# A change to a kernel

A Trainium2 kernel in raw Bass. Each change is traced through the code before it is run; then its result is given, and at the end why.

## The inputs

From the reference program:

~~~python
kernel_name = 'mk_adj_resnorm_d2_adj_r2_12ec9a'
~~~

The reference program's inputs, by name, type and shape:

~~~text
x: float32 [4096, 128]
adj: float32 [4096, 4096]
L0_gnn_gcn_w: float32 [128, 128]
L0_gnn_gcn_b: float32 [128]
L0_gnn_ln_g: float32 [128]
L0_gnn_ln_b: float32 [128]
L0_gnn_w_in: float32 [128, 512]
L0_gnn_conv_w: float32 [256, 4]
L0_gnn_conv_b: float32 [256]
L0_gnn_w_xp: float32 [256, 40]
L0_gnn_w_dt: float32 [8, 256]
L0_gnn_b_dt: float32 [256]
L0_gnn_A_log: float32 [256, 16]
L0_gnn_D_skip: float32 [256]
L0_gnn_w_out: float32 [256, 128]
L1_gnn_x2: float32 [4096, 128]
L1_gnn_eps1: float32 [1]
L1_gnn_eps2: float32 [1]
L1_gnn_W1: float32 [3, 128, 128]
L1_gnn_b1: float32 [3, 128]
L1_gnn_W2: float32 [3, 128, 128]
L1_gnn_b2: float32 [3, 128]
L1_gnn_Wm: float32 [128, 256]
L1_gnn_bm: float32 [128]
~~~

## The kernel

This version passes the check below. Parts that the changes do not touch are left out, as marked.

~~~python
import concourse.bass as bass
from concourse import mybir
from contextlib import ExitStack
F32 = mybir.dt.float32
ALU = mybir.AluOpType
ACT = mybir.ActivationFunctionType
P = 128
N = 4096
D = 128
T = 512
NC = N // T
JT = T // P
G = 2
Q = 32
S = 16
R = 8
KC = 4
HALO = KC - 1
L = 3
NBLK = N // T
RING = 4
SLOTS = 4
SLOTS_C = 3
AHEAD = 2
KEEP = 5
EPS = 1e-5
PIECES = 2
STAGES = 4
MOVES_0 = 2
WARM, WARM_W = 2, 256
LOG_EXP = "natural_log_exp_and_others"
ROW_B = 16
ROW_DT = (0, 64)
XP = 64
XP_ROWS = 16 + 2 * S
PACK = {}
_at = 0
for _n, _w in (("gcn_w", D), ("w_in", 4 * P), ("w_xp", G * (R + 2 * S)), ("w_out", G * D),
               ("W1", L * D), ("W2", L * D), ("Wm", 2 * D),
               ("ln_g", 1), ("ln_b", 1), ("conv_w", G * KC), ("conv_b", G),
               ("D_skip", G), ("A_log", G * S), ("b1", L), ("b2", L)):
    PACK[_n] = (_at, _at + _w)
    _at += _w
PACK_W = _at
def row(what, n, columns):
    return [(what, n, m) for m in columns]
ALL = range(NBLK)
ONE, X, X2, X1, DOUBLE = ("x", "x2"), ("x",), ("x2",), ("x1",), ("x2", "x1")
def mixed(*lists):
    return [b for q in range(max(len(p) for p in lists)) for p in lists for b in p[q:q + 1]]
RAMP = row(X, 0, ALL)
FILL_BLOCKS = row(X, 1, ALL)
FILL = {"gcn": 12, "in_x": 7, "x_proj": 3, "dt": 10}
CHUNK_BLOCKS = [
    [(("x2", "x"), 2, 0)] + row(ONE, 2, ALL[1:]) + row(ONE, 3, ALL[:2]),
    row(ONE, 3, ALL[2:]) + row(ONE, 4, ALL[:4]),
    row(ONE, 4, ALL[4:]) + row(X, 5, ALL[:6]) + row(X1, 2, (0, 1)) + row(X, 5, (6, 7)) + row(X1, 3, (0, 1))
    + row(X, 6, (0,)),
    row(X, 6, (1,)) + row(X1, 4, (0, 1)) + mixed(row(X, 6, ALL[2:]), row(X2, 0, ALL[3:])) + row(DOUBLE, 0, ALL[:3]),
    row(X, 7, (0,)) + row(DOUBLE, 1, (0, 1)) + mixed(row(X, 7, ALL[1:]), row(X2, 1, ALL[4:])) + row(DOUBLE, 1, (2, 3)),
    row(DOUBLE, 5, ALL[:4]) + row(X2, 5, (5, 6)) + row(DOUBLE, 5, (4,)) + row(X2, 5, (7,))
    + row(X1, 2, (2, 3, 4)) + row(X1, 4, (2, 3, 4)) + row(X1, 3, (2, 3, 4)),
    row(DOUBLE, 6, (0,)) + row(X1, 7, (0, 1)) + row(DOUBLE, 6, ALL[1:5]) + row(X2, 6, (6, 7)) + row(DOUBLE, 6, (5,))
    + row(X1, 0, (3, 4, 5)) + row(X1, 1, (4, 5)),
    row(X2, 7, (0, 1)) + row(DOUBLE, 7, ALL[2:6]) + row(X2, 7, (7,)) + row(DOUBLE, 7, (6,))
    + row(X1, 2, (5, 6)) + row(X1, 3, (5, 6)) + row(X1, 4, (5, 6)),
]
AFTER_BLOCKS = row(X1, 0, (6,)) + row(X1, 1, (6,)) + row(X1, 6, (6,)) + row(X1, 5, (5, 6))
TAIL_BLOCKS = [b for n in range(NC) for b in row(X1, n, (NC - 1,))]
X2_ROWS = (2, 3, 4, 0, 1, 5, 6, 7)
X1_FIRST = (0, 1, 5, 6)
SUMS = [("two", 2, (0, 1)), ("two", 3, (0, 1)),
        ("two", 4, (0, 1)), ("two", 0, (0, 1, 2)),
# ... lines 74 to 79 left out
BANK = [bank for bank, _, _ in SUMS]
LOADS = RAMP + FILL_BLOCKS
FIRST = []
for _blocks in CHUNK_BLOCKS:
    FIRST.append(len(LOADS))
    LOADS = LOADS + _blocks
AFTER_AT = len(LOADS)
LOADS = LOADS + AFTER_BLOCKS
TAIL_AT = len(LOADS)
LOADS = LOADS + TAIL_BLOCKS
assert sorted((part, n, m) for what, n, m in LOADS for part in what) == sorted(
    (part, n, m) for part in ("x", "x1", "x2") for n in range(NC) for m in range(NBLK))
def chunk_blocks(c):
    return CHUNK_BLOCKS[c]
def block_steps(blk):
    return [(part, jt) for part in blk[0] for jt in range(JT)]
def blocks_with(part, n):
    return [i for i, blk in enumerate(LOADS) if part in blk[0] and blk[1] == n]
FIRST_OF = {(part, n): blocks_with(part, n)[0] for part in ("x", "x2") for n in range(NC)}
LAST_OF = {(part, n): blocks_with(part, n)[-1] for part in ("x", "x2") for n in range(NC)}
X2_DOUBLE = [n for n in X2_ROWS if LOADS[LAST_OF["x2", n]][0] == DOUBLE]
SUM_OF = {i: next(q for q, (_, n, ms) in enumerate(SUMS) if blk[1] == n and blk[2] in ms)
          for i, blk in enumerate(LOADS) if "x1" in blk[0]}
OPENS = [min(i for i in SUM_OF if SUM_OF[i] == q) for q in range(len(SUMS))]
CLOSES = [max(i for i in SUM_OF if SUM_OF[i] == q) for q in range(len(SUMS))]
assert CLOSES == sorted(CLOSES)
def sum_before(no):
    return max([q for q in range(no) if BANK[q] == BANK[no]], default=-1)
def origin(c):
    return 4
def mlps(c):
    if c == 0:
        return []
    if c < NC - 1:
        return [(c - 1, (25, 27, 29, 31))]
    return [(6, (6, 9, 12, 15)), (7, (22, 24, 26, 28))]
def chain_steps(c):
    table = {}
    def put(unit, half, name, n):
        table.setdefault((unit, half), []).append((name, n))
    put(0, 1, "z", c)
    if c:
        put(1, 1, "out", c - 1)
    for q, halves in mlps(c):
        for l, at in enumerate(halves):
            put(at // 2, at % 2, f"mlp{l}", q)
    if c + 1 < NC:
        at = tuple(2 * origin(c) + q for q in (-2, 4, 9, 12))
        for name, q in zip(("gcn", "in_x", "x_proj", "dt"), at):
            put(q // 2, q % 2, name, c + 1)
    return table
COST = {"z": 2, "out": 2, "in_x": 2}
def spread_blocks(c):
    table = chain_steps(c)
    blocks = range(FIRST[c], FIRST[c] + len(chunk_blocks(c)))
    parts = []
    for i in blocks:
        what, _, m = LOADS[i]
        if what == ONE and m == NBLK - 2:
            parts += [(b, q) for lo in (0, JT) for b in (i, i + 1) for q in range(lo, lo + JT)]
        elif what != ONE or m < NBLK - 2:
            parts += [(i, q) for q in range(len(block_steps(LOADS[i])))]
    assert sorted(parts) == [(i, q) for i in blocks for q in range(len(block_steps(LOADS[i])))]
    fixed = [sum(COST.get(name, 1) for name, _ in table.get((u, h), ())) for u in range(S) for h in range(2)]
    share = (len(parts) + sum(fixed)) / (2 * S)
    done, at, units = 0.0, 0, []
    for slot in range(2 * S):
        done += fixed[slot]
        segment = []
        while at < len(parts) and (done + 0.5 <= share * (slot + 1) or slot == 2 * S - 1):
            i, q = parts[at]
            if segment and segment[-1][0] == i:
                segment[-1] = (i, segment[-1][1], q + 1)
            else:
                segment.append((i, q, q + 1))
            done += 1
            at += 1
        units.append(segment)
    return [[units[2 * u], units[2 * u + 1]] for u in range(S)]
BLOCKS = [spread_blocks(c) for c in range(NC)]
def unit_of(i, q):
    return next(((c, u) for c in range(NC) for u in range(S) for h in range(2)
                 for b, lo, hi in BLOCKS[c][u][h] if b == i and lo <= q < hi), None)
UNIT_OF = {i: unit_of(i, len(block_steps(LOADS[i])) - 1) for i in range(FIRST[0], FIRST[-1] + len(chunk_blocks(NC - 1)))}
def rows_complete(n, part):
    i = LAST_OF[part, n]
    return unit_of(i, block_steps(LOADS[i]).index((part, JT - 1)))
def sums_added(c, unit):
    return sum(1 for i in CLOSES if i in UNIT_OF and UNIT_OF[i] < (c, unit))
def sums_here(c, unit):
    before = (c, unit - 1) if unit else (c - 1, S - 1)
    return [no for no, i in enumerate(CLOSES) if UNIT_OF.get(i) == before]
for _no, _i in enumerate(OPENS):
    if BANK[_no] == "two" and _i in UNIT_OF:
        _c, _u = unit_of(_i, block_steps(LOADS[_i]).index(("x1", 0)))
        assert UNIT_OF[CLOSES[_no]][0] == _c and (_c, _u) >= (_c, 1)
        assert _c == NC - 1 or UNIT_OF[CLOSES[_no]][1] < origin(_c) + 2 or _u > origin(_c) + 5
def two_layer_graph_kernel(nc, blocks, x_d, x2_d, pack_d, w_dt_d, eps1_d, eps2_d, bm_d, gb_d, rows_d, out_d):
    ctx = ExitStack()
    with ctx:
        def sb(name, shape, dt=F32):
            return ctx.enter_context(nc.sbuf_tensor(name, shape, dt))
        def pb(name, shape=(P, T)):
            return ctx.enter_context(nc.psum_tensor(name, list(shape), F32))
        def sem(name):
            return ctx.enter_context(nc.semaphore(name))
        x_s = sb("x_s", [P, N // P, D])
        x2_s = sb("x2_s", [P, N // P, D])
        ring = sb("ring", [P, RING, JT, T])
# ... lines 189 to 191 left out
        dtu = sb("dtu", [P, 2, G, T])
        gate = sb("gate", [P, G, T])
        y = sb("y", [P, 2, G, T])
        bh = sb("bh", [P, 3, G, T])
        prod = sb("prod", [P, 2, G, T])
        spread = sb("spread", [P, SLOTS, T])
# ... lines 198 to 205 left out
        dbc = sb("dbc", [P, T])
        mb = sb("mb", [P, 2, T])
        x1 = sb("x1", [P, KEEP, JT, D])
# ... lines 209 to 215 left out
        A = sb("A", [P, G, S])
# ... lines 217 to 228 left out
        def w(name):
            return pack[:, PACK[name][0]:PACK[name][1]]
# ... lines 231 to 239 left out
        hr4 = hr[:, :].rearrange("p (t n) -> p t n", t=JT)
        r4 = dbc[:, :].rearrange("p (t n) -> p t n", t=JT)
        p_x = pb("p_x")
        p_x2 = pb("p_x2")
        p_two = pb("p_two")
        p_dA = [pb("p_dA0"), pb("p_dA1")]
        p_h = pb("p_h", (P, G, T))
        p_m = pb("p_m")
        p_m4 = p_m[:, :].rearrange("p (t n) -> p t n", t=JT)
        gb_tiles = gb[:, :].rearrange("p (t n) -> p t n", t=1).to_broadcast([P, JT, D])
        bm_tiles = bm[:, :].rearrange("p (t n) -> p t n", t=1).to_broadcast([P, JT, D])
        def both(row):
            return row.rearrange("p (g t) -> p g t", g=1).to_broadcast([P, G, T])
        s_pack, s_wdt, s_consts_in = sem("s_pack"), sem("s_wdt"), sem("s_consts_in")
        s_xs = [sem(f"s_xs{i}") for i in range(NBLK)]
        s_x2s = [sem(f"s_x2s{i}") for i in range(NBLK)]
        s_zero, s_A, s_idle = sem("s_zero"), sem("s_A"), sem("s_idle")
        s_wx3, s_scales, s_one_row = (sem(n) for n in ("s_wx3", "s_scales", "s_one_row"))
        s_bxzp, s_win, s_bias = (sem(n) for n in ("s_bxzp", "s_win", "s_bias"))
        s_tile = [sem(f"s_tile{i}") for i in range(PIECES * JT)]
        s_blk = [sem(f"s_blk{i}") for i in range(RING)]
        s_blk_used = sem("s_blk_used")
        s_rows, s_dA = sem("s_rows"), sem("s_dA")
        s_spread = [sem(f"s_spread{i}") for i in range(SLOTS)]
        s_spread_C = [sem(f"s_spread_C{i}") for i in range(SLOTS_C)]
        s_bmul, s_scan, s_cmul = sem("s_bmul"), sem("s_scan"), sem("s_cmul")
        s_state, s_acc = sem("s_state"), sem("s_acc")
        s_px, s_px2, s_ax, s_ax2 = (sem(n) for n in ("s_px", "s_px2", "s_ax", "s_ax2"))
        s_h0, s_gcn, s_gb, s_relu, s_hst, s_hrs, s_norm, s_turn, s_h = (sem(n) for n in (
            "s_h0", "s_gcn", "s_gb", "s_relu", "s_hst", "s_hrs", "s_norm", "s_turn", "s_h"))
        s_xc, s_halo, s_xcopy, s_xcv, s_tap, s_conv, s_u = (sem(n) for n in (
            "s_xc", "s_halo", "s_xcopy", "s_xcv", "s_tap", "s_conv", "s_u"))
        s_z, s_zcopy, s_gate = sem("s_z"), sem("s_zcopy"), sem("s_gate")
        s_dbcp, s_xpart, s_xsum, s_dbc = (sem(n) for n in ("s_dbcp", "s_xpart", "s_xsum", "s_dbc"))
        s_dtp, s_abs, s_sp, s_dtsum, s_dt, s_dtu, s_yinit = (sem(n) for n in (
            "s_dtp", "s_abs", "s_sp", "s_dtsum", "s_dt", "s_dtu", "s_yinit"))
        s_ysum, s_yg, s_o, s_r, s_stats, s_rv, s_shift, s_x1 = (sem(n) for n in (
            "s_ysum", "s_yg", "s_o", "s_r", "s_stats", "s_rv", "s_shift", "s_x1"))
        s_mm2, s_mr2, s_res0, s_res1, s_two_add = (sem(n) for n in ("s_mm2", "s_mr2", "s_res0", "s_res1", "s_two_add"))
        s_l, s_f, s_mg, s_fr, s_fst, s_fv, s_fin, s_fin_dve = (sem(n) for n in (
            "s_l", "s_f", "s_mg", "s_fr", "s_fst", "s_fv", "s_fin", "s_fin_dve"))
        s_out = [sem(f"s_out{i}") for i in range(STAGES)]
        def wait(eng, s, value):
            if value > 0:
                eng.wait_ge(s, value)
        def filled(i):
            return s_blk[i % RING], 16 * (i // RING + (i % RING >= PIECES))
        def sum_bank(no):
            return {"two": p_two, "x": p_x, "x2": p_x2}[BANK[no]]
        def stage(k):
            return dtu[:, k % STAGES // 2, k % 2, :].rearrange("p (t n) -> p t n", t=JT)
        def last_r(k):
            return prod[:, k % 4 // 2, k % 2, :].rearrange("p (t n) -> p t n", t=JT)
        def fcount(k, l):
            done = 0
            for t in range(NC + 5):
                for ll in (2, 1, 0):
                    kk = t - 1 - ll
                    if 0 <= kk < NC:
                        done += 1
                        if (kk, ll) == (k, l):
                            return done
            return 0
        def normalise(eng, k, tiles, part, s_done):
            if k >= STAGES:
                eng.wait_ge(s_out[k % STAGES], 16 * (k // STAGES))
            eng.wait_ge(s_fv, 2 * part + 2)
            for q in tiles:
                last = eng.tensor_scalar(stage(k)[:, q, :], last_r(k)[:, q, :], mv[:, k % 4, q, 0:1],
                                         rstd[:, k % 4, q:q + 1], ALU.subtract, ALU.mult)
            last.then_inc(s_done, 1)
        def end_parts(k):
            if not 0 <= k < NC:
                return []
            if k < NC - 1:
                return [(k, slice(0, JT))]
            return [(k, slice(0, JT // 2)), (k + 1, slice(JT // 2, JT))]
        def sums_of_y(i):
            return (S - 1) * (i // S) + min(i % S + 1, S - 1) if i >= 0 else 0
        def layer_bank(l):
            return (p_dA[0][:, :], p_dA[1][:, :], p_h[:, 0, :])[l]
        def merge_bank(part):
            return (p_h[:, 1, :], p_m[:, :])[part % 2].rearrange("p (t n) -> p t n", t=JT)
        block = ctx.enter_context(nc.Block())
        @block.sync
        def _(sp_):
            def load(i):
                _, n, m = LOADS[i]
                wait(sp_, s_blk_used, i - RING + 1)
                sp_.dma_start(ring[:, i % RING, :, :], blocks[n, m]).then_inc(s_blk[i % RING], 16)
            for i in range(PIECES):
                for jt in range(JT):
                    sp_.dma_start(ring[:, i, jt, :], blocks[0, i, :, jt]).then_inc(s_tile[JT * i + jt], 16)
            for k in range(PIECES, NBLK):
                load(k)
            for row in ROW_DT:
                sp_.dma_start(w_dt[row:row + R + 1, :], w_dt_d).then_inc(s_wdt, 16)
            sp_.dma_start(scale1[:, :], eps1_d).then_inc(s_consts_in, 16)
            sp_.dma_start(scale2[:, :], eps2_d).then_inc(s_consts_in, 16)
# ... lines 339 to 359 left out
        def _(pe):
            def first(i, part, jt):
                _, n, m = LOADS[i]
                bank, tiles, s_taken, taken = ((p_x, x_s, s_ax, n) if part == "x" else
                                               (p_x2, x2_s, s_ax2, X2_ROWS.index(n)))
                opens = jt == 0 and i == FIRST_OF[part, n]
                closes = jt == JT - 1 and i == LAST_OF[part, n]
                if opens:
                    wait(pe, s_taken, taken)
                if part == "x2" and jt == 0 and i < FIRST[1]:
                    pe.wait_ge(s_x2s[m], 16)
                return pe.matmul(bank[:, :], tiles[:, JT * m + jt, :], ring[:, i % RING, jt, :],
                                 start=opens, stop=closes)
            def second(i, jt, chunk, unit):
# ... lines 374 to 379 left out
                if opens:
# ... lines 381 to 385 left out
                    else:
                        pe.wait_ge(s_zcopy, G * (chunk + 1))
                        if unit > origin(chunk) and chunk + 1 < NC:
                            pe.wait_ge(s_dtu, G * (chunk + 1) + 1)
                return pe.matmul(sum_bank(no)[:, :], x1[:, m % KEEP, jt, :], ring[:, i % RING, jt, :],
                                 start=opens, stop=closes)
            def block_part(i, lo, hi, chunk=NC - 1, unit=S):
                steps = block_steps(LOADS[i])
                if lo == 0 and i >= PIECES:
                    pe.wait_ge(*filled(i))
                for q in range(lo, hi):
                    part, jt = steps[q]
                    last = second(i, jt, chunk, unit) if part == "x1" else first(i, part, jt)
                    if q == len(steps) - 1:
                        last.then_inc(s_blk_used, 1)
                    elif part in ("x", "x2") and jt == JT - 1 and i == LAST_OF[part, LOADS[i][1]]:
                        last.then_inc(s_px if part == "x" else s_px2, 1)
            def adjacency(c, unit, half):
                for i, lo, hi in BLOCKS[c][unit][half]:
                    block_part(i, lo, hi, c, unit)
            def step(name, n):
                if name == "gcn":
# ... lines 408 to 412 left out
                    for t in range(JT):
                        last = pe.matmul(p_m4[:, t, :], ax[:, n % 2, P * t:P * (t + 1)], gcn_w, start=True, stop=True)
                    last.then_inc(s_gcn, 1)
                elif name == "in_x":
                    pe.wait_ge(s_h, n + 1)
                    if n == 0:
                        pe.wait_ge(s_h0, 1)
                        pe.wait_ge(s_win, 1)
                    pe.matmul(p_m[:, :], w_in[:, 0:P], hr[:, :], start=True, stop=True).then_inc(s_xc, 1)
                    wait(pe, s_zcopy, G * n)
                    if n >= 1:
                        pe.wait_ge(s_two_add, 1 + sums_added(n - 1, origin(n - 1) + 2))
                    pe.matmul(p_two[:, :], w_in[:, P:2 * P], hr[:, :], start=True, stop=True).then_inc(s_xc, 1)
                elif name == "z":
                    pe.wait_ge(s_dtu, G * (n + 1))
                    wait(pe, s_res0, n - 1)
                    pe.matmul(p_m[:, :], w_in[:, P * G:P * (G + 1)], hr[:, :], start=True, stop=True).then_inc(s_z, 1)
                    pe.wait_ge(s_two_add, 1 + sums_added(n, 0))
                    pe.matmul(p_two[:, :], w_in[:, P * (G + 1):P * (G + 2)], hr[:, :],
                              start=True, stop=True).then_inc(s_z, 1)
                elif name == "x_proj":
                    pe.wait_ge(s_u, G * (n + 1))
# ... lines 435 to 437 left out
                elif name == "dt":
                    pe.wait_ge(s_dbc, n + 1)
                    for g, bank in ((1, p_two), (0, p_m)):
                        rows = slice(ROW_DT[g], ROW_DT[g] + R + 1)
                        pe.matmul(bank[:, :], w_dt[rows, P * g:P * (g + 1)], dbc[rows, :],
                                  start=True, stop=True).then_inc(s_dtp, 1)
                elif name == "out":
                    pe.wait_ge(s_yg, n + 1)
# ... lines 446 to 454 left out
                elif name == "mlp0":
                    pe.wait_ge(s_ax2, n + 1)
                    if n < 6:
                        pe.wait_ge(s_dtu, G * (n + 3))
                    elif n == 6:
                        pe.wait_ge(s_r, NC - 1)
                    else:
                        pe.wait_ge(s_res0, n)
                    pe.matmul(p_m[:, :], W2[:, 0, :], ax2[:, n % 2, :], start=True, stop=True).then_inc(s_mm2, 1)
                elif name in ("mlp1", "mlp2"):
                    l = int(name[3])
                    pe.wait_ge(s_mr2, L * n + l)
                    pe.matmul(p_m[:, :], W2[:, l, :], mb[:, (l - 1) % 2, :], start=True, stop=True).then_inc(s_mm2, 1)
                elif name == "mlp3":
                    pe.wait_ge(s_mr2, L * n + L)
                    for t in range(JT):
                        last = pe.matmul(p_m4[:, t, :], mb[:, 0, P * t:P * (t + 1)], Wm[:, 1, :],
                                         start=True, stop=True)
                    last.then_inc(s_mm2, 1)
            pe.wait_ge(s_idle, 1)
            for _ in range(WARM):
                pe.matmul(p_m[:, 0:WARM_W], sq[:, 0:P], sq[:, 0:WARM_W], start=True, stop=True)
            for k in range(NBLK):
                if k:
                    pe.wait_ge(s_xs[k], 16)
                if k < PIECES:
                    for jt in range(JT):
                        pe.wait_ge(s_tile[JT * k + jt], 32 if k == 0 and jt < 2 else 16)
                        block_part(k, jt, jt + 1)
                else:
                    block_part(k, 0, JT)
            pe.wait_ge(s_pack, 16)
            for q in range(2 * G):
                last = pe.matmul(p_h[:, 1, q:q + 1], w_in[:, P * q:P * (q + 1)], w("ln_b"), start=True, stop=True)
            last.then_inc(s_bxzp, 1)
            pe.wait_ge(s_wx3, 1)
            pe.wait_ge(s_wdt, 32)
            tile = 0
            for name in ("gcn", "in_x", "x_proj", "dt"):
                step(name, 0)
                for _ in range(FILL.get(name, 0)):
                    block_part(NBLK + tile // JT, tile % JT, tile % JT + 1)
                    tile += 1
            assert tile == JT * len(FILL_BLOCKS)
            for c in range(NC):
                table = chain_steps(c)
                for unit in range(S):
                    for half in range(2):
                        for name, n in table.get((unit, half), ()):
                            step(name, n)
                        adjacency(c, unit, half)
            block_part(AFTER_AT, 0, JT)
            step("out", NC - 1)
            for i in range(AFTER_AT + 1, TAIL_AT):
                block_part(i, 0, JT)
            for t in range(NC + 5):
                if t < NC:
                    block_part(TAIL_AT + t, 0, JT)
                if 0 <= t - 4 < NC:
                    k = t - 4
                    pe.wait_ge(s_f, fcount(k, 2))
                    for part, tiles in end_parts(k):
                        wait(pe, s_fr, part - 1)
                        for jt in range(JT)[tiles]:
                            last = pe.matmul(merge_bank(part)[:, jt, :], sq[:, P * jt:P * (jt + 1)], Wm[:, 0, :],
                                             start=True, stop=True)
                        last.then_inc(s_mg, 1)
                for l, src in ((2, ax[:, 1, :]), (1, hr[:, :]), (0, None)):
                    k = t - 1 - l
                    if 0 <= k < NC:
# ... lines 525 to 527 left out
                        else:
                            pe.wait_ge(s_two_add, SUM_OF[TAIL_AT + k] + 2)
                            wait(pe, s_f, fcount(k - 1, 0))
                            moving = acc2[:, T * k:T * (k + 1)]
                        pe.matmul(layer_bank(l), W1[:, l, :], moving, start=True, stop=True).then_inc(s_l, 1)
        @block.scalar
        def _(act):
            def decay(c, unit):
                i = S * c + unit
                if unit == 0:
                    act.wait_ge(s_dt, G * (c + 1))
                for g in range(G):
                    wait(act, s_scan, G * (i - 1) + g + 1)
                    act.activation(p_dA[g][:, :], dt_[:, c % 2, g, :], ACT.Exp,
                                   scale=A[:, g, unit:unit + 1]).then_inc(s_dA, 1)
            def spread_row(i):
                c, unit = i // S, i % S
                if unit == 0:
                    act.wait_ge(s_rows, 16 * (c + 1))
                wait(act, s_bmul, i - SLOTS + 1)
                act.dma_start(spread[:, i % SLOTS, :],
                              rows_d[c % 2, unit:unit + 1, :].to_broadcast([P, T])).then_inc(s_spread[i % SLOTS], 16)
            def spread_row_C(i):
                c, unit = i // S, i % S
                if unit == 0:
                    act.wait_ge(s_rows, 16 * (c + 1))
                wait(act, s_cmul, i - SLOTS_C + 1)
                act.dma_start(spread_C[:, i % SLOTS_C, :], rows_d[c % 2, S + unit:S + unit + 1, :].to_broadcast([P, T])
                              ).then_inc(s_spread_C[i % SLOTS_C], 16)
            def take_x(n):
                if LOADS[LAST_OF["x", n]][0] == ONE:
                    act.wait_ge(s_px, n - 1)
                else:
                    act.wait_ge(s_blk_used, LAST_OF["x", n] + 1)
                wait(act, s_gcn, n - 1)
                act.activation(ax[:, n % 2, :], p_x[:, :], ACT.Copy).then_inc(s_ax, 1)
            def take_x2(n):
                q = X2_ROWS.index(n)
                if LOADS[LAST_OF["x2", n]][0][-1] == "x2":
                    act.wait_ge(s_blk_used, LAST_OF["x2", n] + 1)
                else:
                    act.wait_ge(s_px2, 1 + X2_DOUBLE.index(n))
                wait(act, s_mm2, 4 * (q - 2) + 1)
                act.activation(ax2[:, q % 2, :], p_x2[:, :], ACT.Copy).then_inc(s_ax2, 1)
            def step(name, n):
                b = n % 2
                if name == "norm":
                    act.wait_ge(s_hst, 2 * n + 2)
                    act.activation(rstd[:, 2 + b, :], mv[:, 2 + b, :, 1], ACT.Ln, bias=eps_t[:, :]).then_inc(s_hrs, 1)
                    act.wait_ge(s_hrs, 4 * n + 1)
                    act.activation(rstd[:, 2 + b, :], rstd[:, 2 + b, :], ACT.Exp, scale=-0.5).then_inc(s_hrs, 1)
                    act.wait_ge(s_hrs, 4 * n + 2)
                    act.activation(nrstd_h[:, :], rstd[:, 2 + b, :], ACT.Copy, scale=-1.0).then_inc(s_hrs, 1)
                    act.wait_ge(s_hrs, 4 * n + 3)
                    for t in range(JT):
                        last = act.activation(shift_h[:, t:t + 1], mv[:, 2 + b, t, 0:1], ACT.Copy,
                                              scale=nrstd_h[:, t:t + 1])
                    last.then_inc(s_hrs, 1)
                    act.wait_ge(s_hrs, 4 * n + 4)
                    for t in range(JT):
                        last = act.activation(sq4[:, t, :], sq4[:, t, :], ACT.Identity,
                                              bias=shift_h[:, t:t + 1], scale=rstd[:, 2 + b, t:t + 1])
                    last.then_inc(s_norm, 1)
                elif name == "moves":
                    act.wait_ge(s_turn, n + 1)
                    wait(act, s_z, G * n)
                    for q in range(P // Q if n else MOVES_0):
                        for r in range(P // Q):
                            last = act.activation(hr4[Q * r:Q * (r + 1), :, Q * q:Q * (q + 1)],
                                                  turned[Q * q:Q * (q + 1), :, Q * r:Q * (r + 1)], ACT.Copy)
                    last.then_inc(s_h, 1)
                elif name == "in_x":
                    if n == 0:
# ... lines 601 to 619 left out
                elif name == "silu":
                    wait(act, s_dtu, G * n)
                    wait(act, s_yinit, G * n)
                    for g, bank in ((0, p_m), (1, p_two)):
# ... lines 624 to 630 left out
                elif name == "x_part":
                    act.wait_ge(s_dbcp, n + 1)
                    act.activation(sq[0:XP_ROWS, :], p_m[XP:XP + XP_ROWS, :], ACT.Copy).then_inc(s_xpart, 1)
                elif name == "rows":
                    act.wait_ge(s_xsum, n + 1)
                    act.dma_start(rows_d[b], dbc[ROW_B:ROW_B + 2 * S, :]).then_inc(s_rows, 16)
                    act.activation(dbc[ROW_DT[1]:ROW_DT[1] + R + 1, :], dbc[0:R + 1, :], ACT.Copy).then_inc(s_dbc, 1)
                elif name == "softplus":
                    for q, (g, bank) in enumerate(((1, p_two), (0, p_m))):
# ... lines 640 to 679 left out
            def steps_of(c):
                table = {}
                def put(unit, name, n):
                    table.setdefault(unit, []).append((name, n))
                put(0, "z", c)
                if c:
                    put(2, "x1", c - 1)
                if c == NC - 1:
                    put(2, "silu_gate", c)
                    put(2, "log_exp", c)
                for q, halves in mlps(c):
                    for l, at in enumerate(halves[:L]):
                        put(at // 2, f"mlp{l}", q)
                if c + 1 < NC:
                    o = origin(c)
                    put(o - 1, "norm", c + 1)
                    put(o, "moves", c + 1)
                    put(o + 2, "in_x", c + 1)
                    put(o + 3, "silu", c + 1)
                    put(o + 3, "silu_gate", c)
                    put(o + 3, "log_exp", c)
                    put(o + 4, "x_part", c + 1)
                    put(o + 5, "rows", c + 1)
                    put(o + 6, "softplus", c + 1)
                    put(o + 7, "dt_copy", c + 1)
                    put(o + 7, "y_init", c + 1)
                return table
# ... lines 707 to 713 left out
                elif k > 4:
                    act.wait_ge(*filled(k - 3))
                act.dma_start(x_s[:, JT * k:JT * (k + 1), :], x_d[k]).then_inc(s_xs[k], 16)
            act.dma_start(pack[:, :], pack_d).then_inc(s_pack, 16)
            act.preload_act_table_set(LOG_EXP)
            act.wait_ge(s_pack, 16)
            act.activation(A[:, :, :], w("A_log").rearrange("p (g s) -> p g s", g=G), ACT.Exp).then_inc(s_A, 1)
            act.wait_ge(s_A, 1)
            act.activation(A[:, :, :], A[:, :, :], ACT.Copy, scale=-1.0).then_inc(s_A, 1)
            take_x(0)
            for name in ("norm", "moves", "in_x", "silu", "log_exp", "x_part", "rows", "softplus", "dt_copy", "y_init"):
                step(name, 0)
                if name == "norm":
                    act.wait_ge(s_scales, 1)
                if name == "softplus":
                    for i in range(AHEAD):
                        spread_row(i)
            act.wait_ge(s_A, 2)
            for i in range(SLOTS_C):
                spread_row_C(i)
                if AHEAD + i < SLOTS:
                    spread_row(AHEAD + i)
            decay(0, 0)
            for c in range(NC):
                table = steps_of(c)
                for unit in range(S):
                    i = S * c + unit
                    if unit < S - 1:
                        decay(c, unit + 1)
                    elif c + 1 < NC:
                        decay(c + 1, 0)
                    if i + SLOTS < S * NC:
                        spread_row(i + SLOTS)
                    if i and i - 1 + SLOTS_C < S * NC:
                        spread_row_C(i - 1 + SLOTS_C)
                    if c == 0 and unit == 0:
                        take_x(1)
                    for name, n in table.get(unit, ()):
                        step(name, n)
                    for n in range(NC):
                        if n >= 2 and rows_complete(n, "x") == (c, unit):
                            take_x(n)
                        if rows_complete(n, "x2") == (c, unit):
                            take_x2(n)
            step("x1", NC - 1)
            for t in range(NC + 5):
                for l, dst in ((2, sq[:, :]), (1, ax[:, 1, :]), (0, hr[:, :])):
# ... lines 761 to 775 left out
        def _(dve):
            def scans(c, unit):
                i = S * c + unit
                dve.wait_ge(s_bmul, i + 1)
                wait(dve, s_cmul, i)
                if unit == 0:
                    wait(dve, s_yg, c)
                wait(dve, s_state, min(i, S * (NC - 1)))
                for g in range(G):
                    dve.wait_ge(s_dA, G * i + g + 1)
                    first = 0.0 if c == 0 else state[:, unit, g:g + 1]
                    dve.tensor_tensor_scan(p_h[:, g, :], p_dA[g][:, :], bh[:, i % 3, g, :], first,
                                           ALU.mult, ALU.add).then_inc(s_scan, 1)
            def times_C(c, unit):
                i = S * c + unit
# ... lines 791 to 794 left out
                if c < NC - 1:
                    dve.tensor_copy(state[:, unit, :], p_h[:, :, T - 1]).then_inc(s_state, 1)
                if unit < S - 1:
                    dve.tensor_tensor(prod[:, i % 2, :, :], p_h[:, :, :], both(spread_C[:, i % SLOTS_C, :]),
                                      ALU.mult).then_inc(s_cmul, 1)
                    return
                b = c % 2
                dve.wait_ge(s_state, min(i + 1, S * (NC - 1)))
                dve.tensor_tensor(p_h[:, :, :], p_h[:, :, :], both(spread_C[:, i % SLOTS_C, :]),
                                  ALU.mult).then_inc(s_cmul, 1)
                dve.wait_ge(s_cmul, i + 1)
                dve.wait_ge(s_acc, sums_of_y(i))
                dve.tensor_tensor(p_h[:, :, :], p_h[:, :, :], y[:, b, :, :], ALU.add).then_inc(s_ysum, 1)
                dve.wait_ge(s_ysum, c + 1)
                dve.wait_ge(s_gate, c + 1)
                dve.tensor_tensor(y[:, b, :, :], p_h[:, :, :], gate[:, :, :], ALU.mult).then_inc(s_yg, 1)
            def taps(n, g):
                bank = (p_m, p_two)[g]
                dve.wait_ge(s_xcv, G * n + g + 1)
                for k in range(KC - 1):
                    if k:
                        dve.wait_ge(s_tap, (KC - 2) * (G * n + g) + k)
                    dve.scalar_tensor_tensor(out=bank[:, :], in0=xcv[:, g, k:k + T], scalar=conv_w[:, g, k:k + 1],
                                             in1=bank[:, :], op0=ALU.mult, op1=ALU.add
                                             ).then_inc(s_tap if k < KC - 2 else s_conv, 1)
            def add_sum(no):
                n = SUMS[no][1]
                dve.wait_ge(s_blk_used, CLOSES[no] + 1)
                dve.tensor_tensor(acc2[:, T * n:T * (n + 1)], sum_bank(no)[:, :], acc2[:, T * n:T * (n + 1)],
                                  ALU.add).then_inc(s_two_add, 1)
            def statistics(src, s_st, n):
                for t in range(JT):
                    last = dve.bn_stats(bn6[:, t, :], src[:, t, :])
                last.then_inc(s_st, 1)
                dve.wait_ge(s_st, 2 * n + 1)
            def aggregate(s_st, b):
                for t in range(JT):
                    last = dve.bn_aggr(mv[:, b, t, :], bn6[:, t, :])
                return last
            def step(name, n):
                b = n % 2
                if name == "stats":
                    dve.wait_ge(s_gcn, n + 1)
                    dve.scalar_tensor_tensor(out=p_m4, in0=gb_tiles, scalar=-1.0, in1=p_m4,
                                             op0=ALU.mult, op1=ALU.max).then_inc(s_gb, 1)
                    dve.wait_ge(s_gb, n + 1)
                    dve.tensor_tensor(sq4, p_m4, gb_tiles, ALU.add).then_inc(s_relu, 1)
                    dve.wait_ge(s_relu, n + 1)
                    for t in range(JT):
                        last = dve.bn_stats(bn6[:, t, :], sq4[:, t, :])
                    last.then_inc(s_hst, 1)
                    dve.wait_ge(s_hst, 2 * n + 1)
                    for t in range(JT):
                        last = dve.bn_aggr(mv[:, 2 + b, t, :], bn6[:, t, :])
                    last.then_inc(s_hst, 1)
                elif name == "turn":
                    dve.wait_ge(s_norm, n + 1)
                    wait(dve, s_h, n)
                    dve.transpose(turned[:, :, :].rearrange("p t n -> p (t n)"), sq[:, :]).then_inc(s_turn, 1)
                elif name == "moves":
                    dve.wait_ge(s_turn, n + 1)
                    for q in range(MOVES_0, P // Q):
                        for r in range(P // Q):
                            last = dve.tensor_copy(hr4[Q * r:Q * (r + 1), :, Q * q:Q * (q + 1)],
                                                   turned[Q * q:Q * (q + 1), :, Q * r:Q * (r + 1)])
                    last.then_inc(s_h0, 1)
                elif name in ("taps0", "taps1"):
                    taps(n, int(name[4]))
                elif name == "x_sum":
# ... lines 864 to 869 left out
                    dve.scalar_tensor_tensor(out=dbc[0:XP_ROWS, :], in0=p_m[0:XP_ROWS, :], scalar=one_row[0:XP_ROWS, :],
                                             in1=sq[0:XP_ROWS, :], op0=ALU.add, op1=ALU.add).then_inc(s_xsum, 1)
                elif name == "dt_sum":
                    dve.wait_ge(s_sp, n + 1)
# ... lines 874 to 876 left out
                elif name == "dtu":
                    dve.wait_ge(s_u, G * (n + 1))
                    for q, (g, bank) in enumerate(((1, p_two), (0, p_m))):
                        dve.wait_ge(s_dt, G * n + q + 1)
                        dve.tensor_tensor(dtu[:, b, g, :], bank[:, :], u[:, g, :], ALU.mult).then_inc(s_dtu, 1)
                elif name == "out":
                    dve.wait_ge(s_o, n + 1)
# ... lines 884 to 897 left out
            def steps_of(c):
                table = {}
                def put(unit, place, name, n):
                    table.setdefault((unit, place), []).append((name, n))
                if c:
                    put(2, 0, "out", c - 1)
                for q, halves in mlps(c):
                    unit = halves[L] // 2
                    put(min(unit + 1, S - 1), int(unit == S - 1), "mlp3", q)
                if c + 1 < NC:
                    o = origin(c)
                    put(o - 1, 0, "stats", c + 1)
                    put(o, 0, "turn", c + 1)
                    put(o + 3, 0, "taps0", c + 1)
                    put(o + 3, 1, "taps1", c + 1)
                    put(o + 5, 0, "x_sum", c + 1)
                    put(o + 7, 0, "dt_sum", c + 1)
                    put(o + 7, 1, "dtu", c + 1)
                return table
            dve.memset(sq[:, :], 0.0).then_inc(s_idle, 1)
            dve.memset(eps_t[:, :], EPS)
            dve.wait_ge(s_pack, 16)
            dve.wait_ge(s_bxzp, 1)
            dve.tensor_scalar(w_in, w_in, w("ln_g"), None, ALU.mult).then_inc(s_win, 1)
            dve.tensor_copy(b_xz[:, :], p_h[:, 1, 0:2 * G]).then_inc(s_bias, 1)
            dve.wait_ge(s_bias, 1)
            for g in range(G):
                last = dve.scalar_tensor_tensor(out=b_cv[:, g:g + 1], in0=b_xz[:, g:g + 1],
                                                scalar=conv_w[:, g, HALO:KC], in1=conv_b[:, g:g + 1],
                                                op0=ALU.mult, op1=ALU.add)
            last.then_inc(s_bias, 1)
            dve.wait_ge(s_consts_in, 64)
            dve.tensor_scalar(scale1[:, :], scale1[:, :], 1.0, 1.0, ALU.add, ALU.add)
            dve.tensor_scalar(scale2[:, :], scale2[:, :], 1.0, 1.0, ALU.add, ALU.add).then_inc(s_scales, 1)
            dve.wait_ge(s_two_add, 1)
            for name in ("stats", "turn", "moves", "taps0", "taps1", "x_sum", "dt_sum", "dtu"):
                step(name, 0)
            for c in range(NC):
                table = steps_of(c)
                for unit in range(S):
                    scans(c, unit)
                    for no in sums_here(c, unit):
                        add_sum(no)
                    for name, n in table.get((unit, 0), ()):
                        step(name, n)
                    times_C(c, unit)
                    for name, n in table.get((unit, 1), ()):
                        step(name, n)
            for no in sums_here(NC, 0):
                add_sum(no)
            add_sum(SUM_OF[AFTER_AT])
            step("out", NC - 1)
            for no in range(SUM_OF[AFTER_AT + 1], SUM_OF[TAIL_AT]):
# ... lines 951 to 953 left out
            tiles = resid[:, JT * (NC - 1):JT * NC, :]
            dve.tensor_tensor(tiles, tiles, x1[:, (NC - 1) % KEEP, :, :], ALU.add).then_inc(s_res1, 1)
            for t in range(NC + 4):
                if t < NC:
# ... lines 958 to 967 left out
                        last = dve.bn_stats(bn6[:, q, :], last_r(k)[:, q, :])
                    last.then_inc(s_fst, 1)
                    dve.wait_ge(s_fst, 2 * part + 1)
                    for q in range(JT)[tiles]:
                        last = dve.bn_aggr(mv[:, k % 4, q, :], bn6[:, q, :])
                    last.then_inc(s_fst, 1)
            normalise(dve, NC - 2, range(JT), NC - 2, s_fin_dve)
            normalise(dve, NC - 1, range(JT // 2, JT), NC, s_fin_dve)
        @block.gpsimd
        def _(pool):
            def times_B(i):
                c, unit = i // S, i % S
                if unit == 0:
                    pool.wait_ge(s_dtu, G * (c + 1))
                wait(pool, s_scan, G * (i - 2))
                pool.wait_ge(s_spread[i % SLOTS], 16 * (i // SLOTS + 1))
                pool.tensor_tensor(bh[:, i % 3, :, :], both(spread[:, i % SLOTS, :]), dtu[:, c % 2, :, :],
                                   ALU.mult).then_inc(s_bmul, 1)
            def add_product(i):
                c, unit = i // S, i % S
                if unit == 0:
                    pool.wait_ge(s_yinit, G * (c + 1))
                pool.wait_ge(s_cmul, i + 1)
                wait(pool, s_acc, sums_of_y(i - 1))
                pool.tensor_tensor(y[:, c % 2, :, :], y[:, c % 2, :, :], prod[:, i % 2, :, :],
                                   ALU.add).then_inc(s_acc, 1)
            def step(name, n):
                if name == "resid":
                    pool.wait_ge(s_x1, n + 1)
                    tiles = resid[:, JT * n:JT * (n + 1), :]
                    if n in X1_FIRST:
                        pool.wait_ge(s_consts_in, 64)
                        pool.tensor_tensor(tiles, bm_tiles, x1[:, n % KEEP, :, :], ALU.add).then_inc(s_res1, 1)
                    else:
                        pool.wait_ge(s_res0, X2_ROWS.index(n) + 1)
                        pool.tensor_tensor(tiles, tiles, x1[:, n % KEEP, :, :], ALU.add).then_inc(s_res1, 1)
            pool.memset(xcv[:, :, 0:HALO], 0.0)
            pool.memset(one_row[:, :], 0.0)
            pool.memset(wx3[:, :, :], 0.0).then_inc(s_zero, 1)
            pool.wait_ge(s_zero, 1)
            pool.affine_select(out=one_row[:, :], in_=one_row[:, :], compare_op=ALU.not_equal, fill=1.0,
                               base=-R, pattern=[[0, 1]], channel_multiplier=1).then_inc(s_one_row, 1)
            pool.memset(acc2[:, :], 0.0).then_inc(s_two_add, 1)
            pool.wait_ge(s_pack, 16)
            pool.tensor_copy(wx3[:, :, 0:R], w_xp[:, :, 0:R])
            pool.tensor_copy(wx3[:, :, ROW_B:ROW_B + S], w_xp[:, :, R:R + S])
            pool.tensor_copy(wx3[:, :, ROW_B + S:ROW_B + 2 * S], w_xp[:, :, R + S:R + 2 * S]).then_inc(s_wx3, 1)
            for i in range(AHEAD):
                times_B(i)
            for c in range(NC):
                for unit in range(S):
                    i = S * c + unit
                    if unit:
                        add_product(i - 1)
                    if i + AHEAD < S * NC:
                        times_B(i + AHEAD)
                    if unit == 5 and c:
                        step("resid", c - 1)
            for k in range(NC - 2):
                normalise(pool, k, range(JT), k, s_fin)
            normalise(pool, NC - 1, range(JT // 2), NC - 1, s_fin)
def kernel(**inputs):
    import numpy as np
# ... lines 1031 to 1033 left out
    def rows(m):
        m = m.reshape(m.shape[0], -1)
        return m.reshape(-1, P, m.shape[1]).transpose(1, 0, 2).reshape(P, -1)
# ... lines 1037 to 1054 left out
    d = {k: nc.dram_tensor(k, v.shape, F32, kind="ExternalInput").ap() for k, v in arrays.items()}
    out = nc.dram_tensor("out_tiles", (NC, P, JT, D), F32, kind="ExternalOutput").ap()
    def spread(ap):
        return ap.rearrange("(a n) -> a n", a=1).to_broadcast([P, ap.shape[0]])
    rows_d = nc.dram_tensor("bc_rows", (2, 2 * S, T), F32, kind="Internal").ap()
# ... lines 1060 to 1065 left out
~~~

## The check

Each version is built for the chip and then run in the instruction-level simulator with its race detector on. The run must end, and the outputs must be finite and agree with the reference within bounds. A version can fail by a data race, a semaphore race, a deadlock, NaN or inf, wrong values, a read of memory that it has not written, or a refusal by the build. The simulator fills memory that was never written with NaN and refuses most reads of bytes that still belong to an earlier tile.

## Change 1, to the kernel above

~~~diff
--- before.py
+++ after.py
@@ -50,12 +50,11 @@
     return [b for q in range(max(len(p) for p in lists)) for p in lists for b in p[q:q + 1]]
 RAMP = row(X, 0, ALL)
 FILL_BLOCKS = row(X, 1, ALL)
-FILL = {"gcn": 12, "in_x": 7, "x_proj": 3, "dt": 10}
+FILL = {"gcn": 10, "in_x": 7, "x_proj": 3, "dt": 12}
 CHUNK_BLOCKS = [
     [(("x2", "x"), 2, 0)] + row(ONE, 2, ALL[1:]) + row(ONE, 3, ALL[:2]),
     row(ONE, 3, ALL[2:]) + row(ONE, 4, ALL[:4]),
-    row(ONE, 4, ALL[4:]) + row(X, 5, ALL[:6]) + row(X1, 2, (0, 1)) + row(X, 5, (6, 7)) + row(X1, 3, (0, 1))
-    + row(X, 6, (0,)),
+    row(ONE, 4, ALL[4:]) + row(X, 5, ALL) + row(X1, 2, (0, 1)) + row(X, 6, (0,)) + row(X1, 3, (0, 1)),
     row(X, 6, (1,)) + row(X1, 4, (0, 1)) + mixed(row(X, 6, ALL[2:]), row(X2, 0, ALL[3:])) + row(DOUBLE, 0, ALL[:3]),
     row(X, 7, (0,)) + row(DOUBLE, 1, (0, 1)) + mixed(row(X, 7, ALL[1:]), row(X2, 1, ALL[4:])) + row(DOUBLE, 1, (2, 3)),
     row(DOUBLE, 5, ALL[:4]) + row(X2, 5, (5, 6)) + row(DOUBLE, 5, (4,)) + row(X2, 5, (7,))
@@ -124,7 +123,7 @@
         for l, at in enumerate(halves):
             put(at // 2, at % 2, f"mlp{l}", q)
     if c + 1 < NC:
-        at = tuple(2 * origin(c) + q for q in (-2, 4, 9, 12))
+        at = tuple(2 * origin(c) + q for q in (-2, 4, 10, 13))
         for name, q in zip(("gcn", "in_x", "x_proj", "dt"), at):
             put(q // 2, q % 2, name, c + 1)
     return table
@@ -265,8 +264,8 @@
         s_bmul, s_scan, s_cmul = sem("s_bmul"), sem("s_scan"), sem("s_cmul")
         s_state, s_acc = sem("s_state"), sem("s_acc")
         s_px, s_px2, s_ax, s_ax2 = (sem(n) for n in ("s_px", "s_px2", "s_ax", "s_ax2"))
-        s_h0, s_gcn, s_gb, s_relu, s_hst, s_hrs, s_norm, s_turn, s_h = (sem(n) for n in (
-            "s_h0", "s_gcn", "s_gb", "s_relu", "s_hst", "s_hrs", "s_norm", "s_turn", "s_h"))
+        s_pick, s_row_0, s_h0, s_gcn, s_gb, s_relu, s_hst, s_hrs, s_norm, s_turn, s_h = (sem(n) for n in (
+            "s_pick", "s_row_0", "s_h0", "s_gcn", "s_gb", "s_relu", "s_hst", "s_hrs", "s_norm", "s_turn", "s_h"))
         s_xc, s_halo, s_xcopy, s_xcv, s_tap, s_conv, s_u = (sem(n) for n in (
             "s_xc", "s_halo", "s_xcopy", "s_xcv", "s_tap", "s_conv", "s_u"))
         s_z, s_zcopy, s_gate = sem("s_z"), sem("s_zcopy"), sem("s_gate")
@@ -316,6 +315,7 @@
             return [(k, slice(0, JT // 2)), (k + 1, slice(JT // 2, JT))]
         def sums_of_y(i):
             return (S - 1) * (i // S) + min(i % S + 1, S - 1) if i >= 0 else 0
+        pick = x1[0:XP_ROWS, 0, 0, :]
         def layer_bank(l):
             return (p_dA[0][:, :], p_dA[1][:, :], p_h[:, 0, :])[l]
         def merge_bank(part):
@@ -492,6 +492,9 @@
             tile = 0
             for name in ("gcn", "in_x", "x_proj", "dt"):
                 step(name, 0)
+                if name == "dt":
+                    pe.wait_ge(s_pick, 2)
+                    pe.matmul(p_h[:, 0, :], pick, dbc[0:XP_ROWS, :], start=True, stop=True).then_inc(s_row_0, 1)
                 for _ in range(FILL.get(name, 0)):
                     block_part(NBLK + tile // JT, tile % JT, tile % JT + 1)
                     tile += 1
@@ -542,11 +545,12 @@
                                    scale=A[:, g, unit:unit + 1]).then_inc(s_dA, 1)
             def spread_row(i):
                 c, unit = i // S, i % S
-                if unit == 0:
+                if unit == 0 or i == 1:
                     act.wait_ge(s_rows, 16 * (c + 1))
                 wait(act, s_bmul, i - SLOTS + 1)
-                act.dma_start(spread[:, i % SLOTS, :],
-                              rows_d[c % 2, unit:unit + 1, :].to_broadcast([P, T])).then_inc(s_spread[i % SLOTS], 16)
+                q = (i - 1) % SLOTS
+                act.dma_start(spread[:, q, :],
+                              rows_d[c % 2, unit:unit + 1, :].to_broadcast([P, T])).then_inc(s_spread[q], 16)
             def spread_row_C(i):
                 c, unit = i // S, i % S
                 if unit == 0:
@@ -726,13 +730,13 @@
                 if name == "norm":
                     act.wait_ge(s_scales, 1)
                 if name == "softplus":
-                    for i in range(AHEAD):
+                    for i in range(1, AHEAD + 1):
                         spread_row(i)
             act.wait_ge(s_A, 2)
             for i in range(SLOTS_C):
                 spread_row_C(i)
-                if AHEAD + i < SLOTS:
-                    spread_row(AHEAD + i)
+                if AHEAD + 1 + i < SLOTS:
+                    spread_row(AHEAD + 1 + i)
             decay(0, 0)
             for c in range(NC):
                 table = steps_of(c)
@@ -932,6 +936,11 @@
             dve.wait_ge(s_two_add, 1)
             for name in ("stats", "turn", "moves", "taps0", "taps1", "x_sum", "dt_sum", "dtu"):
                 step(name, 0)
+            dve.wait_ge(s_row_0, 1)
+            dve.wait_ge(s_dtu, G)
+            for g in range(G):
+                last = dve.tensor_tensor(bh[:, 0, g, :], p_h[:, 0, :], dtu[:, 0, g, :], ALU.mult)
+            last.then_inc(s_bmul, 1)
             for c in range(NC):
                 table = steps_of(c)
                 for unit in range(S):
@@ -980,8 +989,9 @@
                 if unit == 0:
                     pool.wait_ge(s_dtu, G * (c + 1))
                 wait(pool, s_scan, G * (i - 2))
-                pool.wait_ge(s_spread[i % SLOTS], 16 * (i // SLOTS + 1))
-                pool.tensor_tensor(bh[:, i % 3, :, :], both(spread[:, i % SLOTS, :]), dtu[:, c % 2, :, :],
+                q = (i - 1) % SLOTS
+                pool.wait_ge(s_spread[q], 16 * ((i - 1) // SLOTS + 1))
+                pool.tensor_tensor(bh[:, i % 3, :, :], both(spread[:, q, :]), dtu[:, c % 2, :, :],
                                    ALU.mult).then_inc(s_bmul, 1)
             def add_product(i):
                 c, unit = i // S, i % S
@@ -1007,12 +1017,17 @@
             pool.wait_ge(s_zero, 1)
             pool.affine_select(out=one_row[:, :], in_=one_row[:, :], compare_op=ALU.not_equal, fill=1.0,
                                base=-R, pattern=[[0, 1]], channel_multiplier=1).then_inc(s_one_row, 1)
+            pool.memset(pick, 0.0).then_inc(s_pick, 1)
+            pool.wait_ge(s_pick, 1)
+            pool.affine_select(out=pick, in_=pick, compare_op=ALU.not_equal, fill=1.0, base=-ROW_B,
+                               pattern=[[0, D]], channel_multiplier=1).then_inc(s_pick, 1)
             pool.memset(acc2[:, :], 0.0).then_inc(s_two_add, 1)
             pool.wait_ge(s_pack, 16)
             pool.tensor_copy(wx3[:, :, 0:R], w_xp[:, :, 0:R])
             pool.tensor_copy(wx3[:, :, ROW_B:ROW_B + S], w_xp[:, :, R:R + S])
             pool.tensor_copy(wx3[:, :, ROW_B + S:ROW_B + 2 * S], w_xp[:, :, R + S:R + 2 * S]).then_inc(s_wx3, 1)
-            for i in range(AHEAD):
+            pool.wait_ge(s_bmul, 1)
+            for i in range(1, AHEAD):
                 times_B(i)
             for c in range(NC):
                 for unit in range(S):
~~~

### Trace

1. The hunks in order.
- `FILL`: gcn 12→10, dt 10→12.
- `CHUNK_BLOCKS[2]`: X row 5 is now contiguous, then X1 2, X 6(0), X1 3.
- `chain_steps`: x_proj slot 17→18, dt slot 20→21.
- Semaphores `s_pick` and `s_row_0` are new.
- `pick = x1[0:48, 0, 0, :]` is a scratch view.
- PE: a matmul `pick`×`dbc[0:48]` into `p_h[:,0,:]` after dt(0).
- ACT: spread slot becomes `(i-1)%4`, row 0 is dropped, `s_rows` is awaited at i==1.
- DVE: writes `bh[:,0]` from `p_h[:,0]` and increments `s_bmul`.
- Pool: `times_B` uses the new slots; it builds `pick`, waits `s_bmul` 1 and starts at i=1.

2. `FILL` sums to 10+7+3+12 = 32 = JT·8, so the `tile` assert holds. Beside its load, the row-1 opening waits only `s_ax` 1, from `take_x(0)`, which ACT issues before "norm". No fill tile names a later step.

3. `CHUNK_BLOCKS[2]` has the same 17 blocks, 4·8+13·4 = 84 parts, so the coverage assert holds. Fixed cost is 2+2+1+2+1+1+4 = 13, as before; share is 97/32 = 3.03125. Parts done by the end of slot s are floor(share·(s+1)+0.5) less the fixed cost so far.
- X 5 occupies parts 32..63. Slot 12 ends at 39−7 = 32, so part 32 opens in slot 13. Its wait is `s_ax` 5, from `take_x(4)`; X 4 completes at part 23 in slot 9, unit 4. That is earlier.
- Slot 23 ends at 73−9 = 64, so X 5 completes there (unit 11) and "two" for row 2 opens in slot 24, unit 12. It closes at part 71 in slot 26, unit 13; DVE adds it in unit 14.
- X 6(0) opens at part 72 in slot 27 and needs `take_x(5)`, at ACT unit 11. That take waits `s_gcn` 4, from gcn(3) at slot 6 of this chunk.
- "two" for row 3 opens at part 76 in slot 28, unit 14, and closes in unit 15.
Both opens satisfy `_u > origin(_c) + 5`, and the close order stays sorted.

4. Does moving dt to slot 21 deadlock PE? `second` waits `s_dtu, G * (chunk + 1) + 1` on a "two" open past unit 4. An open in unit 10 half 0 would pass the assert but now precede dt on the in-order PE. The total fixed cost is unchanged, so only the ends of slots 17 and 20 move, by one part. Among the opens of the second-layer sums:
- chunk 3 (share 93/32): row 4 opens in slot 2 and closes in slot 5; row 0 opens at part 60, slot 23.
- chunk 4: row 1 begins at part 8, slot 4; the later pair's first x1 part is 68, beyond slot 24's end of 64.
- chunk 5 (share 101/32): part 52 opens X1 2 in slot 19, unit 9, the same slot as before; the assert excludes "two" there; row 4 opens at part 64, slot 23.
- chunk 6: X1 7 starts at part 8, early; X1 0 opens at part 64, slot 24.
None falls in slot 20. The suspected cycle is not reached.

5. Similar cycles through takes: ACT "x_part" in unit 8 now waits for x_proj in slot 18, and softplus in unit 10 for dt in slot 21. A first-layer open in slots 16–17 or 20 might need a take behind those steps. Chunk 1 is the case: slot 19 ends at 58−8 = 50 and slot 20 at 61−8 = 53, formerly 52. Part 52 is the open of x2 row 4, now before dt. Its wait is `s_ax2` 2, from `take_x2(3)`. The x2 part of row 3 ends at part 47; slot 18 ends at 47, so it completes in slot 19, unit 9. ACT runs that take in unit 9 after "rows", which needs only x_proj (slot 18), x_part and DVE's x_sum. Its `decay` needs scan 9, which DVE runs ahead of x_sum in unit 9. Softplus comes a unit later. No cycle.

6. Other chunks at those slots: chunk 0 parts 38..43 and 48..50 lie inside row 2, whose successor opens at part 64 in slot 26. Chunks 2, 3 and 4 are inside row 5 or the mixed rows. Chunk 5 slot 17 holds parts 47..49 and slot 20 parts 55..57; chunk 6 has 45..47 and 53..55. No open is among them. Chunk 7 has neither step.

7. Moved PE steps and banks: x_proj waits `s_u`; dt waits `s_dbc`, after `s_xsum`, so `p_m` has been consumed. `second` is partly left out; the moves do not alter its printed waits.

8. `pick`: Pool zeroes 48×128, waits `s_pick` 1, then `affine_select` with value p−16 fills 1.0 only in partition 16 (`ROW_B`). The wait orders `affine_select` after the memset whose bytes it reads and rewrites. PE waits `s_pick` 2. Shapes: K=48, M=128, N=512, one PSUM bank; output[m,n] = dbc[16,n], exactly `rows_d[0]` row 0.

9. Are all 48 rows of `dbc` written and visible? x_sum writes `dbc[0:XP_ROWS, :]`. The preceding dt waits `s_dbc`, which ACT posts after waiting `s_xsum`. Rows 9..15 come from zeroed `wx3` columns, as far as the partly omitted x_proj shows; x_sum itself reads the same 48 rows. Zero weights therefore multiply finite values.

10. Reuse of the bytes: x1(0) is first written by ACT at chunk 1, unit 2. ACT's `decay(0, 1)` waits `s_scan` 1, and DVE scans only after `s_row_0`, so the pick read precedes it. Later `dbc` writers on DVE follow the same wait. `p_h[:,1]` bias use is another bank; bank 0 is first used by this matmul, then DVE reads it, then scan overwrites it after `s_bmul` 1.

11. The DVE multiply has one PSUM input (`p_h`) and one SBUF input (`dtu`), legal under the skill's PSUM page. `s_dtu` G covers its dtu read. Two instructions post one increment on the second; the skill's tensor-engine page calls DVE strict FIFO, and scans wait `s_bmul` 1 before reading bh.

12. Does `s_bmul` now have two unordered incrementers? Pool executes `pool.wait_ge(s_bmul, 1)` before its first `times_B(1)`, so DVE's is always the first. It also replaces the lost `s_dtu` wait, since DVE waited `s_dtu` G first. Pool's earlier work (`s_wx3`, acc2, pick) is posted before that wait, so PE and DVE can reach row 0.

13. Slots: i=1→0, 2→1, 3→2, 4→3, 5→0. `spread_row(5)` waits `s_bmul` 2, meaning products 0 and 1 are done; Pool awaits 16·(4//4+1) = 32. i=127 uses slot 2 with (126//4+1)·16 = 512; its prior user 123 is covered by `s_bmul` 124. ACT issues 1,2 after softplus, 3 in the C loop, then 4 onward at i=0: each row once. i=1 gets `s_rows` 16. `bh` slot 0 is rewritten by i=3 after `s_scan` 2.

14. Capacity: the visible semaphores come to about 116 of the 256 on the core, of which some are reserved; no buffer was added. The riskiest new access is the `dbc`/`pick` matmul into `p_h`, closed by `s_dbc`, `s_pick` 2 and `s_row_0`; the riskiest schedule shift is x2 row 4 ahead of dt, closed by the take in unit 9. No fault follows from the printed lines, so the forecast is a pass.

Verdict before the run: it passes the check (chance of passing: 87 in 100).

### Result

The version passed the check. It also gave the right result on a Trainium2 chip.

## Why change 1 passed

A near version failed with a data race:

~~~text
RaceCondition: Single-core race (core 0)
READ(bc_rows) without proper synchronization with prior op WRITE(bc_rows) that updates s_rows to 16, but this READ only waited on s_rows >= 0. Both are SDMA packets (numbered per (queue, engine) ring, over the whole run, in the order their producers registered them): prior is packets on HWDGE queue of Activation (qActDynamicHW) engines 0,1,2,3,4,5,6,7,8,9,10,11,12,13,14,15 (#10 on engine 0); current is packets on HWDGE queue of Activation (qActDynamicHW) engines 0,1,2,3,4,5,6,7,8,9,10,11,12,13,14,15 (#11 on engine 0): the two DMAs spray these bytes over their engines differently (or the simula [cut]
[cut]
~~~

From that version to this one:

~~~diff
--- before.py
+++ after.py
@@ -546,5 +546,5 @@
             def spread_row(i):
                 c, unit = i // S, i % S
-                if unit == 0:
+                if unit == 0 or i == 1:
                     act.wait_ge(s_rows, 16 * (c + 1))
                 wait(act, s_bmul, i - SLOTS + 1)
~~~

The easiest place to break is the first read of `rows_d`. The ACT step "rows" stores `dbc` into `rows_d[0]` with `then_inc(s_rows, 16)`. The `spread_row` calls then read that DRAM tensor back from the same ACT queue.

In the old kernel the first caller was `spread_row(0)`. Its `unit == 0` test carried `act.wait_ge(s_rows, 16 * (c + 1))`, and row 1 followed behind it on ACT. Here row 0 comes from the `pick` matmul, and the loop is `for i in range(1, AHEAD + 1)`. The first read is thus i = 1, where `unit == 0` is false. The added `or i == 1` restores the wait at 16, and i = 2 and 3 are issued behind it. From i = 16 on, each chunk's first row has unit 0 again and waits for itself.

The near version lacks only that clause. Its message names a READ of `bc_rows` that "only waited on s_rows >= 0" against the WRITE that raises `s_rows` to 16, both on the Activation queue. Only the "rows" store of chunk 0 raises `s_rows` to 16, and in the printed code the first read of `rows_d` behind it on ACT is `spread_row(1)`. The deciding rule is on the DMA page: DMAs on one queue are not ordered, and only the full completion count says the data has landed.

The trace in hindsight. Step 13 decided it with "i=1 gets `s_rows` 16", but did not say that removing row 0 had taken the wait away. Step 14 named two other places as riskiest, so the real one was closed only in passing.

Step 6 is false in "chunk 0 parts 38..43": slot 15 ends at 44−5 = 39, so slots 16 and 17 hold parts 39..43. The conclusion stands, since row 3 opens at part 64.

Step 7, the zero columns in step 9 and the x1 writer in step 10 rest partly on left-out lines. The pass settles for the simulator the moved dt and x_proj slots, the `pick` matmul and the two `s_bmul` incrementers. The chip run gave the right result.

To carry over. When a change drops the first item of a series of DMA reads, check whether the only wait on the producing DMA's semaphore was tied to that item. The new first item needs the full-count wait, even on the same queue.
